# A fifth table moved from row gathers to one-hot matmul lookup, with lookups and transposes interleaved on TensorE and VectorE

A Trainium2 kernel in raw Bass, reviewed for correctness before it was run.

## The reference

~~~python
import numpy as np
import jax
import jax.numpy as jnp
def _softmax(x, axis=-1):
    return jax.nn.softmax(x, axis=axis)
def _gelu(x):
    return jax.nn.gelu(x, approximate=True)
def _silu(x):
    return jax.nn.silu(x)
def _sigmoid(x):
    return jax.nn.sigmoid(x)
def _layernorm(x, axis=-1, eps=1e-05):
    m = jnp.mean(x, axis=axis, keepdims=True)
    v = jnp.var(x, axis=axis, keepdims=True)
    return (x - m) / jnp.sqrt(v + eps)
def _scatter_add(tgt, idx, src, axis=0):
    return tgt.at[idx].add(src)
def _segment_sum(src, seg, n):
    return jax.ops.segment_sum(src, seg, n)
kernel_name = 'mk_dlrm_tower_d1_rec_r8_c88e78'
def setup_inputs(seed: int=0):
    np.random.seed(seed)
    _w = jnp.asarray
    def _rec_inputs():
        import jax
        import jax.numpy as jnp
        _tk = jax.random.key(seed)
        ids = jnp.stack([jax.random.randint(jax.random.fold_in(_tk, 200 + f), (2048,), 0, v, jnp.int32) for f, v in enumerate([1250, 1000, 125000, 1250, 1250, 1250, 12500, 1000, 12500, 12500, 1250, 1000, 12500, 1250, 1250, 1250, 1000, 1250, 1000, 1000, 12500, 1000, 1250, 1000, 1250, 1000])], axis=1)
        tbl_0 = 0.05 * jax.random.normal(jax.random.fold_in(_tk, 500 + 0), (1250, 128), jnp.float32)
        tbl_1 = 0.05 * jax.random.normal(jax.random.fold_in(_tk, 500 + 1), (1000, 128), jnp.float32)
        tbl_2 = 0.05 * jax.random.normal(jax.random.fold_in(_tk, 500 + 2), (125000, 128), jnp.float32)
        tbl_3 = 0.05 * jax.random.normal(jax.random.fold_in(_tk, 500 + 3), (1250, 128), jnp.float32)
        tbl_4 = 0.05 * jax.random.normal(jax.random.fold_in(_tk, 500 + 4), (1250, 128), jnp.float32)
        tbl_5 = 0.05 * jax.random.normal(jax.random.fold_in(_tk, 500 + 5), (1250, 128), jnp.float32)
        tbl_6 = 0.05 * jax.random.normal(jax.random.fold_in(_tk, 500 + 6), (12500, 128), jnp.float32)
        tbl_7 = 0.05 * jax.random.normal(jax.random.fold_in(_tk, 500 + 7), (1000, 128), jnp.float32)
        tbl_8 = 0.05 * jax.random.normal(jax.random.fold_in(_tk, 500 + 8), (12500, 128), jnp.float32)
        tbl_9 = 0.05 * jax.random.normal(jax.random.fold_in(_tk, 500 + 9), (12500, 128), jnp.float32)
        tbl_10 = 0.05 * jax.random.normal(jax.random.fold_in(_tk, 500 + 10), (1250, 128), jnp.float32)
        tbl_11 = 0.05 * jax.random.normal(jax.random.fold_in(_tk, 500 + 11), (1000, 128), jnp.float32)
        tbl_12 = 0.05 * jax.random.normal(jax.random.fold_in(_tk, 500 + 12), (12500, 128), jnp.float32)
        tbl_13 = 0.05 * jax.random.normal(jax.random.fold_in(_tk, 500 + 13), (1250, 128), jnp.float32)
        tbl_14 = 0.05 * jax.random.normal(jax.random.fold_in(_tk, 500 + 14), (1250, 128), jnp.float32)
        tbl_15 = 0.05 * jax.random.normal(jax.random.fold_in(_tk, 500 + 15), (1250, 128), jnp.float32)
        tbl_16 = 0.05 * jax.random.normal(jax.random.fold_in(_tk, 500 + 16), (1000, 128), jnp.float32)
        tbl_17 = 0.05 * jax.random.normal(jax.random.fold_in(_tk, 500 + 17), (1250, 128), jnp.float32)
        tbl_18 = 0.05 * jax.random.normal(jax.random.fold_in(_tk, 500 + 18), (1000, 128), jnp.float32)
        tbl_19 = 0.05 * jax.random.normal(jax.random.fold_in(_tk, 500 + 19), (1000, 128), jnp.float32)
        tbl_20 = 0.05 * jax.random.normal(jax.random.fold_in(_tk, 500 + 20), (12500, 128), jnp.float32)
        tbl_21 = 0.05 * jax.random.normal(jax.random.fold_in(_tk, 500 + 21), (1000, 128), jnp.float32)
        tbl_22 = 0.05 * jax.random.normal(jax.random.fold_in(_tk, 500 + 22), (1250, 128), jnp.float32)
        tbl_23 = 0.05 * jax.random.normal(jax.random.fold_in(_tk, 500 + 23), (1000, 128), jnp.float32)
        tbl_24 = 0.05 * jax.random.normal(jax.random.fold_in(_tk, 500 + 24), (1250, 128), jnp.float32)
        tbl_25 = 0.05 * jax.random.normal(jax.random.fold_in(_tk, 500 + 25), (1000, 128), jnp.float32)
        _rk = jax.random.fold_in(_tk, 7)
        r_bottom_output = -0.000520686 + 1.00062 * jax.random.normal(jax.random.fold_in(_rk, 101), (2048, 128), jnp.float32)
        W_top1 = 0.0456912 * jax.random.normal(jax.random.fold_in(_tk, 801), (479, 512), jnp.float32)
        W_top2 = 0.0441942 * jax.random.normal(jax.random.fold_in(_tk, 802), (512, 256), jnp.float32)
        W_top3 = 0.0625 * jax.random.normal(jax.random.fold_in(_tk, 803), (256, 1), jnp.float32)
        b_top1 = jnp.zeros((512,), jnp.float32)
        b_top2 = jnp.zeros((256,), jnp.float32)
        return (r_bottom_output, ids, tbl_0, tbl_1, tbl_2, tbl_3, tbl_4, tbl_5, tbl_6, tbl_7, tbl_8, tbl_9, tbl_10, tbl_11, tbl_12, tbl_13, tbl_14, tbl_15, tbl_16, tbl_17, tbl_18, tbl_19, tbl_20, tbl_21, tbl_22, tbl_23, tbl_24, tbl_25, W_top1, b_top1, W_top2, b_top2, W_top3)
    r_bottom_output, ids, tbl_0, tbl_1, tbl_2, tbl_3, tbl_4, tbl_5, tbl_6, tbl_7, tbl_8, tbl_9, tbl_10, tbl_11, tbl_12, tbl_13, tbl_14, tbl_15, tbl_16, tbl_17, tbl_18, tbl_19, tbl_20, tbl_21, tbl_22, tbl_23, tbl_24, tbl_25, W_top1, b_top1, W_top2, b_top2, W_top3 = _rec_inputs()
    def _L0_rec_setup():
        import jax, jax.numpy as jnp
        import numpy as np
        NUM_FEATURES = 27
        _TRIU_I, _TRIU_J = np.triu_indices(NUM_FEATURES, k=1)
        key = jax.random.key(seed)
        k1, k2 = jax.random.split(key)
        bottom_output = jax.random.normal(k1, (2048, 128), dtype=jnp.float32)
        embeddings = jax.random.normal(k2, (2048, 26, 128), dtype=jnp.float32)
        return {'bottom_output': bottom_output, 'embeddings': embeddings}
    _L0_rec_all = _L0_rec_setup()
    _L0_rec_in = {k: v for k, v in _L0_rec_all.items() if k in ()}
    del _L0_rec_all
    return {'r_bottom_output': r_bottom_output, 'ids': ids, 'tbl_0': tbl_0, 'tbl_1': tbl_1, 'tbl_2': tbl_2, 'tbl_3': tbl_3, 'tbl_4': tbl_4, 'tbl_5': tbl_5, 'tbl_6': tbl_6, 'tbl_7': tbl_7, 'tbl_8': tbl_8, 'tbl_9': tbl_9, 'tbl_10': tbl_10, 'tbl_11': tbl_11, 'tbl_12': tbl_12, 'tbl_13': tbl_13, 'tbl_14': tbl_14, 'tbl_15': tbl_15, 'tbl_16': tbl_16, 'tbl_17': tbl_17, 'tbl_18': tbl_18, 'tbl_19': tbl_19, 'tbl_20': tbl_20, 'tbl_21': tbl_21, 'tbl_22': tbl_22, 'tbl_23': tbl_23, 'tbl_24': tbl_24, 'tbl_25': tbl_25, 'W_top1': W_top1, 'b_top1': b_top1, 'W_top2': W_top2, 'b_top2': b_top2, 'W_top3': W_top3}
def reference(r_bottom_output, ids, tbl_0, tbl_1, tbl_2, tbl_3, tbl_4, tbl_5, tbl_6, tbl_7, tbl_8, tbl_9, tbl_10, tbl_11, tbl_12, tbl_13, tbl_14, tbl_15, tbl_16, tbl_17, tbl_18, tbl_19, tbl_20, tbl_21, tbl_22, tbl_23, tbl_24, tbl_25, W_top1, b_top1, W_top2, b_top2, W_top3):
    import jax
    import jax.numpy as jnp
    def _L0_rec_ref(bottom_output, embeddings):
        import jax, jax.numpy as jnp
        import numpy as np
        NUM_FEATURES = 27
        _TRIU_I, _TRIU_J = np.triu_indices(NUM_FEATURES, k=1)
        all_emb = jnp.concatenate([bottom_output[:, None, :], embeddings], axis=1)
        gram = jnp.einsum('bfd,bgd->bfg', all_emb, all_emb)
        return gram[:, _TRIU_I, _TRIU_J]
    e = jnp.stack([tbl_0[ids[:, 0]], tbl_1[ids[:, 1]], tbl_2[ids[:, 2]], tbl_3[ids[:, 3]], tbl_4[ids[:, 4]], tbl_5[ids[:, 5]], tbl_6[ids[:, 6]], tbl_7[ids[:, 7]], tbl_8[ids[:, 8]], tbl_9[ids[:, 9]], tbl_10[ids[:, 10]], tbl_11[ids[:, 11]], tbl_12[ids[:, 12]], tbl_13[ids[:, 13]], tbl_14[ids[:, 14]], tbl_15[ids[:, 15]], tbl_16[ids[:, 16]], tbl_17[ids[:, 17]], tbl_18[ids[:, 18]], tbl_19[ids[:, 19]], tbl_20[ids[:, 20]], tbl_21[ids[:, 21]], tbl_22[ids[:, 22]], tbl_23[ids[:, 23]], tbl_24[ids[:, 24]], tbl_25[ids[:, 25]]], axis=1)
    z = _L0_rec_ref(r_bottom_output, e)
    z = z.reshape(z.shape[0], -1)
    h = jnp.concatenate([z, r_bottom_output], axis=1)
    h = jnp.maximum(h @ W_top1 + b_top1, 0.0)
    h = jnp.maximum(h @ W_top2 + b_top2, 0.0)
    y = h @ W_top3
    return y
_drawn_inputs = setup_inputs
def setup_inputs(seed=0):
    import zlib
    import numpy as np
    out = dict(_drawn_inputs(seed))
    spreads = {'b_top1': (0.0, 0.1), 'b_top2': (0.0, 0.1)}
    factors = {}
    for name, (base, spread) in spreads.items():
        noise = np.random.default_rng([zlib.crc32(name.encode()), seed]).standard_normal(out[name].shape)
        drawn = base * np.exp(spread * noise) if base else spread * noise
        out[name] = jnp.asarray(drawn.astype(out[name].dtype))
    for name, factor in factors.items():
        out[name] = (out[name] * factor).astype(out[name].dtype)
    return out
~~~

## The kernel before

This version passed the check below.

~~~python
from contextlib import ExitStack
import numpy as np
import concourse.bass as bass
from concourse import mybir
ACT = mybir.ActivationFunctionType
ALU = mybir.AluOpType
F32 = mybir.dt.float32
BF16 = mybir.dt.bfloat16
I32 = mybir.dt.int32
P = 128
NUM_TABLES = 26
F = NUM_TABLES + 1
LOOKED_UP = (20, 22, 24, 26)
GATHERED = [f for f in range(1, F) if f not in LOOKED_UP]
GROUP = 4
PARTS = 3
def evenly_spaced(features, most):
    runs = []
    for f in features:
        run = runs[-1] if runs else []
        if run and len(run) < most and (len(run) == 1 or f - run[-1] == run[-1] - run[-2]):
            run.append(f)
        else:
            runs.append([f])
    return runs
GROUPS = evenly_spaced(GATHERED, GROUP)
NG = len(GROUPS)
NL = len(LOOKED_UP)
QUAD = 32
NQUAD = P // QUAD
HALVES = 2
PER_QUAD = P // HALVES // NQUAD
PAIR = 2 * P
CHUNKS = 3
TRIPLES = []
ZROWS = 0
for t in range(0, F - 1, CHUNKS):
    TRIPLES.append((t, t + 1, ZROWS, F - 1 - t))
    ZROWS += F - 1 - t
assert ZROWS <= P
def tower(nc, bottomT, ids, ids_rows, tables, W1, b1, W2, b2, W3, out):
    B = bottomT.shape[1]
    TILES = B // P
    NPAIR_TILES = B // PAIR
    H1, H2 = W1.shape[1], W2.shape[1]
    M1, M2 = H1 // P, H2 // P
    chunk_rows = [ZROWS] * CHUNKS + [P]
    NPAIRS = F * (F - 1) // 2
    V = tables[LOOKED_UP[0] - 1].shape[0]
    VCHUNKS = -(-V // P)
    VROWS = V // VCHUNKS
    assert VROWS * VCHUNKS == V and all(tables[f - 1].shape[0] == V for f in LOOKED_UP)
    PACKED = 16 * len(TRIPLES)
    with ExitStack() as ctx:
        def sb(name, shape, dt=F32):
            return ctx.enter_context(nc.sbuf_tensor(name, shape, dt))
        def sem(name):
            return ctx.enter_context(nc.semaphore(name))
        identity = sb("identity", [P, P])
        ids_all = sb("ids_all", [P, TILES + 1, NUM_TABLES], I32)
        ids_now = [sb(f"ids_now{p}", [P, NUM_TABLES], I32) for p in range(2)]
        rows = [sb(f"rows{p}", [P, F, P]) for p in range(2)]
        embT = sb("embT", [P, PAIR, F])
        row_number_i = sb("row_number_i", [P, VCHUNKS], I32)
        row_number = sb("row_number", [P, VCHUNKS])
        ids_wide = sb("ids_wide", [P, NL, B], I32)
        onehot = [sb(f"onehot{b}", [P, VCHUNKS, PAIR], BF16) for b in range(2)]
        parts = sb("parts", [P, NL, PARTS, VCHUNKS, P], BF16)
        bottom = sb("bottom", [P, B])
        gram = sb("gram", [P, F, PAIR])
        small = gram[0:VROWS].rearrange("p f s -> p (f s)")[:, 0:NL * VCHUNKS * P].rearrange(
            "p (n c d) -> p n c d", n=NL, c=VCHUNKS)
        z = sb("z", [P, CHUNKS, PAIR])
        w1 = sb("w1", [P, CHUNKS + 1, H1])
        w2 = sb("w2", [P, M1, H2])
        w3 = sb("w3", [P, M2])
        bias1 = sb("bias1", [P, M1])
        bias2 = sb("bias2", [P, M2])
        h1 = sb("h1", [P, M1, PAIR])
        h2 = sb("h2", [P, M2, PAIR])
        y = sb("y", [1, PAIR])
        turned = [ctx.enter_context(nc.psum_tensor(f"turned{b}", [P, GROUP, P], F32)) for b in range(2)]
        gram_ps = [ctx.enter_context(nc.psum_tensor(f"gram_ps{h}", [P, PER_QUAD, F], F32)) for h in range(HALVES)]
        looked_ps = [ctx.enter_context(nc.psum_tensor(f"looked_ps{b}", [P, 512], F32)) for b in range(2)]
        mlp_ps = [ctx.enter_context(nc.psum_tensor(f"mlp_ps{b}", [P, 512], F32)) for b in range(2)]
        y_ps = mlp_ps[0][0:1, 0:PAIR]
        ids_loaded = sem("ids_loaded")
        bottom_loaded = sem("bottom_loaded")
        weights_loaded = sem("weights_loaded")
        identity_zero = sem("identity_zero")
        identity_ready = sem("identity_ready")
        pad_ready = sem("pad_ready")
        ids_staged = sem("ids_staged")
        tile_begun = sem("tile_begun")
        gathered = [[sem(f"gathered{p}_{g}") for g in range(NG)] for p in range(2)]
        group_turned = sem("group_turned")
        group_placed = sem("group_placed")
        bottom_placed = sem("bottom_placed")
        wide_loaded = sem("wide_loaded")
        rest_loaded = sem("rest_loaded")
        numbers_made = sem("numbers_made")
        numbers_ready = sem("numbers_ready")
        small_loaded = [sem(f"small_loaded{n}") for n in range(NL)]
        part_cast = [sem(f"part_cast{k}") for k in range(PARTS)]
        rest_left = [sem(f"rest_left{k}") for k in range(PARTS - 1)]
        onehot_built = sem("onehot_built")
        looked_up = sem("looked_up")
        lookup_placed = sem("lookup_placed")
        w1_zero = sem("w1_zero")
        gram_done = sem("gram_done")
        gram_moved = sem("gram_moved")
        z_packed = sem("z_packed")
        h1_done = sem("h1_done")
        h1_ready = sem("h1_ready")
        h2_done = sem("h2_done")
        h2_ready = sem("h2_ready")
        y_done = sem("y_done")
        y_ready = sem("y_ready")
        y_stored = sem("y_stored")
        WEIGHT_LOADS = F - 1 + 1 + 4
        LAST = NPAIR_TILES - 1
        def uses_before(i, n):
            if n >= 2:
                return NL * i + n - 1
            return NL * i - (NL - n) % 2
        block = ctx.enter_context(nc.Block())
        @block.sync
        def _(sp):
            sp.dma_start(ids_all[:, 0:TILES, :], ids.rearrange("(t p) f -> p t f", p=P)).then_inc(ids_loaded, 16)
            for n in range(NL):
                sp.dma_start(ids_wide[:, n, 0:PAIR], ids_rows[n:n + 1, 0:PAIR].to_broadcast([P, PAIR])).then_inc(wide_loaded, 16)
            sp.dma_start(bottom[:], bottomT).then_inc(bottom_loaded, 16)
            sp.wait_ge(w1_zero, 1)
            w1_row = 0
            for f in range(F - 1):
                first_f, first_g, row, n = TRIPLES[f // CHUNKS]
                row += f + 1 - first_g
                n = F - 1 - f
                sp.dma_start(w1[row:row + n, f - first_f, :], W1[w1_row:w1_row + n, :]).then_inc(weights_loaded, 16)
                w1_row += n
            sp.dma_start(w1[:, CHUNKS, :], W1[NPAIRS:NPAIRS + P, :]).then_inc(weights_loaded, 16)
            for n in range(NL):
                sp.dma_start(ids_wide[:, n, PAIR:B], ids_rows[n:n + 1, PAIR:B].to_broadcast([P, B - PAIR])).then_inc(rest_loaded, 16)
            def pack(b, moved, at=0, width=PAIR, first=False):
                if not first:
                    sp.wait_ge(h1_done, M1 * b)
                sp.wait_ge(gram_moved, HALVES * moved)
                for f, g, row, n in TRIPLES:
                    sp.dma_start(z[row:row + n, :, at:at + width],
                                 gram[g:g + n, f:f + CHUNKS, at:at + width]).then_inc(z_packed, 16)
            pack(0, 2, first=True)
            with sp.Fori(1, LAST) as i:
                pack(i, 2 * i + 2)
            pack(LAST, TILES - 1, 0, P)
            pack(LAST + 1, TILES, P, P)
        @block.gpsimd
        def _(pool):
            pool.memset(identity[:], 0.0).then_inc(identity_zero, 1)
            pool.wait_ge(identity_zero, 1)
            pool.affine_select(out=identity[:], in_=identity[:], compare_op=ALU.not_equal, fill=1.0, base=0,
                               pattern=[[-1, P]], channel_multiplier=1).then_inc(identity_ready, 1)
            pool.iota(row_number_i[:], pattern=[[VROWS, VCHUNKS]], base=0, channel_multiplier=1).then_inc(numbers_made, 1)
            def gather(i, p, first):
                if not first:
                    pool.wait_ge(group_turned, NG * (2 * i + p - 1))
                pool.wait_ge(ids_staged, 2 * i + p + 1)
                pool.sem_inc(tile_begun, 1)
                for g, features in enumerate(GROUPS):
                    for f in features:
                        pool.indirect_dma_start(
                            rows[p][:, f, :], None, tables[f - 1],
                            bass.IndirectOffsetOnAxis(ap=ids_now[p][:, f - 1:f], axis=0),
                        ).then_inc(gathered[p][g], 16)
            for p in range(2):
                gather(0, p, True)
            with pool.Fori(1, NPAIR_TILES) as i:
                for p in range(2):
                    gather(i, p, False)
        @block.tensor
        def _(pe):
            def look_up(i, first):
                for n in range(NL):
                    if first:
                        pe.wait_ge(part_cast[PARTS - 1], n + 1)
                    pe.wait_ge(onehot_built, NL * i + n + 1)
                    if not (first and n < 2):
                        pe.wait_ge(lookup_placed, uses_before(i, n))
                    for c in range(VCHUNKS):
                        for part in range(PARTS):
                            mm = pe.matmul(looked_ps[n % 2][:, 0:PAIR], parts[0:VROWS, n, part, c, :],
                                           onehot[n % 2][0:VROWS, c, :], start=(c == 0 and part == 0),
                                           stop=(c == VCHUNKS - 1 and part == PARTS - 1))
                    mm.then_inc(looked_up, 1)
            def turn(i, p, first):
                for g, features in enumerate(GROUPS):
                    b = (NG * p + g) % 2
                    pe.wait_ge(gathered[p][g], 16 * len(features) * (i + 1))
                    if not (first and NG * p + g < 2):
                        pe.wait_ge(group_placed, NG * (2 * i + p) + g - 1)
                    for k, f in enumerate(features):
                        mm = pe.transpose(turned[b][:, k, :], rows[p][:, f, :], identity[:])
                    mm.then_inc(group_turned, 1)
            def grams(i, p, first):
                pe.wait_ge(group_placed, NG * (2 * i + p + 1))
                pe.wait_ge(bottom_placed, i + 1)
                pe.wait_ge(lookup_placed, NL * (i + 1))
                for h in range(HALVES):
                    if not (first and p == 0):
                        pe.wait_ge(gram_moved, HALVES * (2 * i + p - 1) + h + 1)
                    for q in range(PER_QUAD):
                        for c in range(NQUAD):
                            e = embT[:, P * p + (h * NQUAD + c) * PER_QUAD + q, :]
                            mm = pe.matmul(gram_ps[h][QUAD * c:QUAD * c + F, q, :], e, e, start=True, stop=True)
                    mm.then_inc(gram_done, 1)
            def mlp(j, column, width=PAIR, at=0, first=False):
                pe.wait_ge(z_packed, PACKED * (j + 1))
                for m in range(M1):
                    if m == 0 and not first:
                        pe.wait_ge(y_ready, j)
                    if m >= 2:
                        pe.wait_ge(h1_ready, M1 * j + m - 1)
                    for k, n in enumerate(chunk_rows):
                        x = z[0:n, k, at:at + width] if k < CHUNKS else bottom[:, bass.ds(column, width)]
                        mm = pe.matmul(mlp_ps[m % 2][:, 0:width], w1[0:n, k, P * m:P * m + P], x,
                                       start=(k == 0), stop=(k == CHUNKS))
                    mm.then_inc(h1_done, 1)
                for m in range(M2):
                    for k in range(M1):
                        if m == 0:
                            pe.wait_ge(h1_ready, M1 * j + max(k + 1, M1 - 1))
                        mm = pe.matmul(mlp_ps[m % 2][:, 0:width], w2[:, k, P * m:P * m + P], h1[:, k, 0:width],
                                       start=(k == 0), stop=(k == M1 - 1))
                    mm.then_inc(h2_done, 1)
                for k in range(M2):
                    pe.wait_ge(h2_ready, M2 * j + k + 1)
                    mm = pe.matmul(y_ps[:, 0:width], w3[:, k:k + 1], h2[:, k, 0:width], start=(k == 0), stop=(k == M2 - 1))
                mm.then_inc(y_done, 1)
            pe.wait_ge(identity_ready, 1)
            look_up(0, True)
            for p in range(2):
                turn(0, p, True)
                grams(0, p, True)
            pe.wait_ge(weights_loaded, 16 * WEIGHT_LOADS)
            pe.wait_ge(bottom_loaded, 16)
            look_up(1, False)
            turn(1, 0, False)
            grams(1, 0, False)
            mlp(0, 0, first=True)
            turn(1, 1, False)
            grams(1, 1, False)
            with pe.Fori(2, LAST) as i:
                look_up(i, False)
                turn(i, 0, False)
                grams(i, 0, False)
                mlp(i - 1, PAIR * (i - 1))
                turn(i, 1, False)
                grams(i, 1, False)
            look_up(LAST, False)
            turn(LAST, 0, False)
            grams(LAST, 0, False)
            mlp(LAST - 1, PAIR * (LAST - 1))
            mlp(LAST, B - PAIR, P, 0)
            turn(LAST, 1, False)
            grams(LAST, 1, False)
            mlp(LAST + 1, B - P, P, P)
        @block.vector
        def _(dve):
            def stage_ids(t, slot):
                dve.tensor_copy(ids_now[slot][:], ids_all[:, bass.ds(t, 1), :].rearrange("p a f -> p (a f)")).then_inc(ids_staged, 1)
            def build_onehot(i, n, first):
                if not (first and n < 2):
                    dve.wait_ge(looked_up, uses_before(i, n))
                for c in range(VCHUNKS):
                    ins = dve.tensor_scalar(onehot[n % 2][:, c, :], ids_wide[:, n, bass.ds(PAIR * i, PAIR)],
                                            row_number[:, c:c + 1], None, ALU.is_equal)
                ins.then_inc(onehot_built, 1)
            def place_bottom(i, first):
                if not first:
                    dve.wait_ge(gram_done, 2 * HALVES * i)
                dve.tensor_copy(embT[:, :, 0], bottom[:, bass.ds(PAIR * i, PAIR)]).then_inc(bottom_placed, 1)
            def place(i, p, first):
                if not first:
                    dve.wait_ge(gram_done, HALVES * (2 * i + p - 1))
                for g, features in enumerate(GROUPS):
                    n = len(features)
                    step = features[1] - features[0] if n > 1 else 1
                    dve.wait_ge(group_turned, NG * (2 * i + p) + g + 1)
                    dve.tensor_copy(embT[:, P * p:P * p + P, features[0]:features[-1] + 1:step],
                                    turned[(NG * p + g) % 2][:, 0:n, :].rearrange("p f s -> p s f"),
                                    ).then_inc(group_placed, 1)
            def subtract_part(n, part):
                dve.wait_ge(part_cast[part], n + 1)
                dve.tensor_tensor(small[:, n], small[:, n], parts[0:VROWS, n, part], ALU.subtract
                                  ).then_inc(rest_left[part], 1)
            dve.memset(ids_all[:, TILES, :], 0).then_inc(pad_ready, 1)
            dve.wait_ge(ids_loaded, 16)
            stage_ids(0, 0)
            dve.wait_ge(pad_ready, 1)
            stage_ids(1, 1)
            dve.wait_ge(numbers_made, 1)
            dve.tensor_copy(row_number[:], row_number_i[:]).then_inc(numbers_ready, 1)
            dve.memset(w1[:], 0.0).then_inc(w1_zero, 1)
            subtract_part(0, 0)
            dve.wait_ge(numbers_ready, 1)
            dve.wait_ge(wide_loaded, 16 * NL)
            for n in range(NL):
                if n + 1 < NL:
                    subtract_part(n + 1, 0)
                build_onehot(0, n, True)
                subtract_part(n, 1)
            dve.wait_ge(bottom_loaded, 16)
            place_bottom(0, True)
            place(0, 0, True)
            stage_ids(2, 0)
            place(0, 1, True)
            dve.wait_ge(rest_loaded, 16 * NL)
            with dve.Fori(1, NPAIR_TILES) as i:
                stage_ids(2 * i + 1, 1)
                for n in range(NL):
                    build_onehot(i, n, False)
                place_bottom(i, False)
                place(i, 0, False)
                stage_ids(2 * i + 2, 0)
                place(i, 1, False)
        @block.scalar
        def _(act):
            def place_lookup(i, n):
                act.wait_ge(looked_up, NL * i + n + 1)
                act.copy(embT[:, :, LOOKED_UP[n]], looked_ps[n % 2][:, 0:PAIR]).then_inc(lookup_placed, 1)
            def place_lookups(i):
                act.wait_ge(gram_done, 2 * HALVES * i)
                for n in range(NL):
                    place_lookup(i, n)
            def cast_part(n, part):
                if part == 0:
                    act.wait_ge(small_loaded[n], 16)
                else:
                    act.wait_ge(rest_left[part - 1], n + 1)
                act.copy(parts[0:VROWS, n, part], small[:, n]).then_inc(part_cast[part], 1)
            for n, f in enumerate(LOOKED_UP):
                act.dma_start(small[:, n], tables[f - 1].rearrange("(c p) d -> p c d", p=VROWS)
                              ).then_inc(small_loaded[n], 16)
            act.dma_start(w2[:], W2.rearrange("(k p) n -> p k n", p=P)).then_inc(weights_loaded, 16)
            for tile, dram in ((w3, W3), (bias1, b1), (bias2, b2)):
                act.dma_start(tile[:], dram).then_inc(weights_loaded, 16)
            cast_part(0, 0)
            cast_part(1, 0)
            for n in range(NL):
                cast_part(n, 1)
                if n + 2 < NL:
                    cast_part(n + 2, 0)
                cast_part(n, 2)
                if n > 0:
                    place_lookup(0, n - 1)
            place_lookup(0, NL - 1)
            def move_gram(i, p, first):
                if p == 0 and not first:
                    act.wait_ge(z_packed, PACKED * i)
                for h in range(HALVES):
                    act.wait_ge(gram_done, HALVES * (2 * i + p) + h + 1)
                    for c in range(NQUAD):
                        s = P * p + (h * NQUAD + c) * PER_QUAD
                        ins = act.copy(gram[0:F, :, s:s + PER_QUAD],
                                       gram_ps[h][QUAD * c:QUAD * c + F, :, :].rearrange("f s g -> f g s"))
                    ins.then_inc(gram_moved, 1)
            def mlp(j, column, width=PAIR, first=False):
                for m in range(M1):
                    act.wait_ge(h1_done, M1 * j + m + 1)
                    if m == 0 and not first:
                        act.wait_ge(h2_done, M2 * j)
                    act.activation(h1[:, m, 0:width], mlp_ps[m % 2][:, 0:width], ACT.Relu,
                                   bias=bias1[:, m:m + 1]).then_inc(h1_ready, 1)
                for m in range(M2):
                    act.wait_ge(h2_done, M2 * j + m + 1)
                    if m == 0 and not first:
                        act.wait_ge(y_done, j)
                    act.activation(h2[:, m, 0:width], mlp_ps[m % 2][:, 0:width], ACT.Relu,
                                   bias=bias2[:, m:m + 1]).then_inc(h2_ready, 1)
                act.wait_ge(y_done, j + 1)
                if not first:
                    act.wait_ge(y_stored, 16 * j)
                act.copy(y[:, 0:width], y_ps[:, 0:width]).then_inc(y_ready, 1)
                act.wait_ge(y_ready, j + 1)
                act.dma_start(out[:, bass.ds(column, width)], y[:, 0:width]).then_inc(y_stored, 16)
            for p in range(2):
                move_gram(0, p, True)
            act.wait_ge(weights_loaded, 16 * WEIGHT_LOADS)
            place_lookups(1)
            move_gram(1, 0, False)
            mlp(0, 0, first=True)
            move_gram(1, 1, False)
            with act.Fori(2, LAST) as i:
                place_lookups(i)
                move_gram(i, 0, False)
                mlp(i - 1, PAIR * (i - 1))
                move_gram(i, 1, False)
            place_lookups(LAST)
            move_gram(LAST, 0, False)
            mlp(LAST - 1, PAIR * (LAST - 1))
            mlp(LAST, B - PAIR, P)
            move_gram(LAST, 1, False)
            mlp(LAST + 1, B - P, P)
            act.wait_ge(y_stored, 16 * (LAST + 2))
def kernel(**inputs):
    import concourse.bacc as bacc
    from concourse.bass_utils import run_bass_kernel_spmd
    nc = bacc.Bacc("TRN2", target_bir_lowering=False, num_devices=1)
    arrays = {}
    def dram(name, a):
        arrays[name] = np.ascontiguousarray(a)
        return nc.dram_tensor(name, arrays[name].shape, mybir.dt.from_np(arrays[name].dtype), kind="ExternalInput").ap()
    bottomT = dram("bottomT", np.asarray(inputs["r_bottom_output"]).T)
    ids = dram("ids", inputs["ids"])
    ids_rows = dram("ids_rows", np.asarray(inputs["ids"]).T[[f - 1 for f in LOOKED_UP]])
    tables = [dram(f"tbl_{n}", inputs[f"tbl_{n}"]) for n in range(NUM_TABLES)]
    W1 = dram("W1", inputs["W_top1"])
    b1 = dram("b1", np.asarray(inputs["b_top1"]).reshape(-1, P).T)
    W2 = dram("W2", inputs["W_top2"])
    b2 = dram("b2", np.asarray(inputs["b_top2"]).reshape(-1, P).T)
    W3 = dram("W3", np.asarray(inputs["W_top3"]).reshape(-1, P).T)
    B = arrays["ids"].shape[0]
    out = nc.dram_tensor("out", (1, B), F32, kind="ExternalOutput").ap()
    tower(nc, bottomT, ids, ids_rows, tables, W1, b1, W2, b2, W3, out)
    r = run_bass_kernel_spmd(nc, [arrays], core_ids=[0])
    return np.asarray(r.results[0]["out"]).reshape(B, 1)
~~~

## The change

The change moves feature 17 (a 1000-row table) from per-row indirect gathers to the one-hot matmul path, so five tables are looked up and 21 are gathered. It splits `look_up`, `turn` and `place` into single steps. Lookups can then alternate with the first tile's transposes, and the second tile's transposes can fill the places in `mlp` where TensorE would wait for activations. VectorE's loop is reordered to match, building later one-hots between placements.

~~~diff
--- before.py
+++ after.py
@@ -9,9 +9,9 @@
 I32 = mybir.dt.int32
 P = 128
 NUM_TABLES = 26
 F = NUM_TABLES + 1
-LOOKED_UP = (20, 22, 24, 26)
+LOOKED_UP = (17, 20, 22, 24, 26)
 GATHERED = [f for f in range(1, F) if f not in LOOKED_UP]
 GROUP = 4
 PARTS = 3
 def evenly_spaced(features, most):
@@ -177,31 +177,35 @@
                 for p in range(2):
                     gather(i, p, False)
         @block.tensor
         def _(pe):
-            def look_up(i, first):
-                for n in range(NL):
-                    if first:
-                        pe.wait_ge(part_cast[PARTS - 1], n + 1)
-                    pe.wait_ge(onehot_built, NL * i + n + 1)
-                    if not (first and n < 2):
-                        pe.wait_ge(lookup_placed, uses_before(i, n))
-                    for c in range(VCHUNKS):
-                        for part in range(PARTS):
-                            mm = pe.matmul(looked_ps[n % 2][:, 0:PAIR], parts[0:VROWS, n, part, c, :],
-                                           onehot[n % 2][0:VROWS, c, :], start=(c == 0 and part == 0),
-                                           stop=(c == VCHUNKS - 1 and part == PARTS - 1))
-                    mm.then_inc(looked_up, 1)
-            def turn(i, p, first):
-                for g, features in enumerate(GROUPS):
-                    b = (NG * p + g) % 2
-                    pe.wait_ge(gathered[p][g], 16 * len(features) * (i + 1))
-                    if not (first and NG * p + g < 2):
-                        pe.wait_ge(group_placed, NG * (2 * i + p) + g - 1)
-                    for k, f in enumerate(features):
-                        mm = pe.transpose(turned[b][:, k, :], rows[p][:, f, :], identity[:])
-                    mm.then_inc(group_turned, 1)
-            def grams(i, p, first):
+            def look_up(i, n, first=False):
+                if first:
+                    pe.wait_ge(part_cast[PARTS - 1], n + 1)
+                pe.wait_ge(onehot_built, NL * i + n + 1)
+                if not (first and n < 2):
+                    pe.wait_ge(lookup_placed, uses_before(i, n))
+                for c in range(VCHUNKS):
+                    for part in range(PARTS):
+                        mm = pe.matmul(looked_ps[n % 2][:, 0:PAIR], parts[0:VROWS, n, part, c, :],
+                                       onehot[n % 2][0:VROWS, c, :], start=(c == 0 and part == 0),
+                                       stop=(c == VCHUNKS - 1 and part == PARTS - 1))
+                mm.then_inc(looked_up, 1)
+            def turn(i, p, g, first=False):
+                b = (NG * p + g) % 2
+                pe.wait_ge(gathered[p][g], 16 * len(GROUPS[g]) * (i + 1))
+                if not (first and NG * p + g < 2):
+                    pe.wait_ge(group_placed, NG * (2 * i + p) + g - 1)
+                for k, f in enumerate(GROUPS[g]):
+                    mm = pe.transpose(turned[b][:, k, :], rows[p][:, f, :], identity[:])
+                mm.then_inc(group_turned, 1)
+            def look_up_and_turn(i):
+                for n in range(max(NL, NG)):
+                    if n < NL:
+                        look_up(i, n)
+                    if n < NG:
+                        turn(i, 0, n)
+            def grams(i, p, first=False):
                 pe.wait_ge(group_placed, NG * (2 * i + p + 1))
                 pe.wait_ge(bottom_placed, i + 1)
                 pe.wait_ge(lookup_placed, NL * (i + 1))
                 for h in range(HALVES):
@@ -211,9 +215,9 @@
                         for c in range(NQUAD):
                             e = embT[:, P * p + (h * NQUAD + c) * PER_QUAD + q, :]
                             mm = pe.matmul(gram_ps[h][QUAD * c:QUAD * c + F, q, :], e, e, start=True, stop=True)
                     mm.then_inc(gram_done, 1)
-            def mlp(j, column, width=PAIR, at=0, first=False):
+            def mlp(j, column, width=PAIR, at=0, i=None, first=False):
                 pe.wait_ge(z_packed, PACKED * (j + 1))
                 for m in range(M1):
                     if m == 0 and not first:
                         pe.wait_ge(y_ready, j)
@@ -223,52 +227,55 @@
                         x = z[0:n, k, at:at + width] if k < CHUNKS else bottom[:, bass.ds(column, width)]
                         mm = pe.matmul(mlp_ps[m % 2][:, 0:width], w1[0:n, k, P * m:P * m + P], x,
                                        start=(k == 0), stop=(k == CHUNKS))
                     mm.then_inc(h1_done, 1)
+                    if i is not None:
+                        turn(i, 1, m)
                 for m in range(M2):
                     for k in range(M1):
                         if m == 0:
                             pe.wait_ge(h1_ready, M1 * j + max(k + 1, M1 - 1))
                         mm = pe.matmul(mlp_ps[m % 2][:, 0:width], w2[:, k, P * m:P * m + P], h1[:, k, 0:width],
                                        start=(k == 0), stop=(k == M1 - 1))
                     mm.then_inc(h2_done, 1)
+                    if i is not None and m < M2 - 1:
+                        turn(i, 1, M1 + m)
                 for k in range(M2):
                     pe.wait_ge(h2_ready, M2 * j + k + 1)
                     mm = pe.matmul(y_ps[:, 0:width], w3[:, k:k + 1], h2[:, k, 0:width], start=(k == 0), stop=(k == M2 - 1))
                 mm.then_inc(y_done, 1)
+                if i is not None:
+                    for g in range(M1 + M2 - 1, NG):
+                        turn(i, 1, g)
             pe.wait_ge(identity_ready, 1)
-            look_up(0, True)
+            for n in range(NL):
+                look_up(0, n, True)
             for p in range(2):
-                turn(0, p, True)
+                for g in range(NG):
+                    turn(0, p, g, True)
                 grams(0, p, True)
             pe.wait_ge(weights_loaded, 16 * WEIGHT_LOADS)
             pe.wait_ge(bottom_loaded, 16)
-            look_up(1, False)
-            turn(1, 0, False)
-            grams(1, 0, False)
-            mlp(0, 0, first=True)
-            turn(1, 1, False)
-            grams(1, 1, False)
+            look_up_and_turn(1)
+            grams(1, 0)
+            mlp(0, 0, i=1, first=True)
+            grams(1, 1)
             with pe.Fori(2, LAST) as i:
-                look_up(i, False)
-                turn(i, 0, False)
-                grams(i, 0, False)
-                mlp(i - 1, PAIR * (i - 1))
-                turn(i, 1, False)
-                grams(i, 1, False)
-            look_up(LAST, False)
-            turn(LAST, 0, False)
-            grams(LAST, 0, False)
+                look_up_and_turn(i)
+                grams(i, 0)
+                mlp(i - 1, PAIR * (i - 1), i=i)
+                grams(i, 1)
+            look_up_and_turn(LAST)
+            grams(LAST, 0)
             mlp(LAST - 1, PAIR * (LAST - 1))
-            mlp(LAST, B - PAIR, P, 0)
-            turn(LAST, 1, False)
-            grams(LAST, 1, False)
+            mlp(LAST, B - PAIR, P, 0, i=LAST)
+            grams(LAST, 1)
             mlp(LAST + 1, B - P, P, P)
         @block.vector
         def _(dve):
             def stage_ids(t, slot):
                 dve.tensor_copy(ids_now[slot][:], ids_all[:, bass.ds(t, 1), :].rearrange("p a f -> p (a f)")).then_inc(ids_staged, 1)
-            def build_onehot(i, n, first):
+            def build_onehot(i, n, first=False):
                 if not (first and n < 2):
                     dve.wait_ge(looked_up, uses_before(i, n))
                 for c in range(VCHUNKS):
                     ins = dve.tensor_scalar(onehot[n % 2][:, c, :], ids_wide[:, n, bass.ds(PAIR * i, PAIR)],
@@ -277,18 +284,18 @@
             def place_bottom(i, first):
                 if not first:
                     dve.wait_ge(gram_done, 2 * HALVES * i)
                 dve.tensor_copy(embT[:, :, 0], bottom[:, bass.ds(PAIR * i, PAIR)]).then_inc(bottom_placed, 1)
-            def place(i, p, first):
-                if not first:
+            def place(i, p, g, first=False):
+                if g == 0 and not first:
                     dve.wait_ge(gram_done, HALVES * (2 * i + p - 1))
-                for g, features in enumerate(GROUPS):
-                    n = len(features)
-                    step = features[1] - features[0] if n > 1 else 1
-                    dve.wait_ge(group_turned, NG * (2 * i + p) + g + 1)
-                    dve.tensor_copy(embT[:, P * p:P * p + P, features[0]:features[-1] + 1:step],
-                                    turned[(NG * p + g) % 2][:, 0:n, :].rearrange("p f s -> p s f"),
-                                    ).then_inc(group_placed, 1)
+                features = GROUPS[g]
+                n = len(features)
+                step = features[1] - features[0] if n > 1 else 1
+                dve.wait_ge(group_turned, NG * (2 * i + p) + g + 1)
+                dve.tensor_copy(embT[:, P * p:P * p + P, features[0]:features[-1] + 1:step],
+                                turned[(NG * p + g) % 2][:, 0:n, :].rearrange("p f s -> p s f"),
+                                ).then_inc(group_placed, 1)
             def subtract_part(n, part):
                 dve.wait_ge(part_cast[part], n + 1)
                 dve.tensor_tensor(small[:, n], small[:, n], parts[0:VROWS, n, part], ALU.subtract
                                   ).then_inc(rest_left[part], 1)
@@ -309,20 +316,27 @@
                 build_onehot(0, n, True)
                 subtract_part(n, 1)
             dve.wait_ge(bottom_loaded, 16)
             place_bottom(0, True)
-            place(0, 0, True)
+            for g in range(NG):
+                place(0, 0, g, True)
             stage_ids(2, 0)
-            place(0, 1, True)
+            for g in range(NG):
+                place(0, 1, g, True)
             dve.wait_ge(rest_loaded, 16 * NL)
             with dve.Fori(1, NPAIR_TILES) as i:
                 stage_ids(2 * i + 1, 1)
-                for n in range(NL):
-                    build_onehot(i, n, False)
+                build_onehot(i, 0)
+                build_onehot(i, 1)
                 place_bottom(i, False)
-                place(i, 0, False)
+                for n in range(max(NL, NG)):
+                    if n < NG:
+                        place(i, 0, n)
+                    if n + 2 < NL:
+                        build_onehot(i, n + 2)
                 stage_ids(2 * i + 2, 0)
-                place(i, 1, False)
+                for g in range(NG):
+                    place(i, 1, g)
         @block.scalar
         def _(act):
             def place_lookup(i, n):
                 act.wait_ge(looked_up, NL * i + n + 1)
~~~

## The check

The check is the build for the chip, then a run in the instruction-level simulator with its race detector on. The run must end, and the outputs must be finite and agree with the reference within bounds. The ways it can end:

A. it passes
B. a data race: two accesses to the same memory (SBUF, PSUM or DRAM) that nothing orders, a PSUM bank conflict among them
C. a semaphore race: a wait that different increments can meet, or an increment or clear that is not ordered with a wait and can change what the wait sees
D. deadlock or hang: instructions wait on each other for ever, whether the build finds the cycle, the simulator stops, or the run times out
E. NaN or inf turns up in an output or on the way
F. wrong values: finite, but they differ from the reference by more than the check allows
G. a read of memory that was never written or still holds another tile's data, or an access out of bounds
H. the build refuses the kernel: no space, an operand or instruction that the hardware rules do not allow, or a check of the builder such as low-precision accumulation
I. the chip stops the program with an error

## The review, before the run

**Derived constants.** `tbl_16`, `tbl_19`, `tbl_21`, `tbl_23` and `tbl_25` all have 1000 rows, so `VROWS`=125, `VCHUNKS`=8 and the assert holds. `GROUPS` becomes four runs of four, then [18,19] and [21,23,25]. `NG` stays 6, and the slices `18:20:1` and `21:26:2` select exactly those features. Bottom, groups and lookups together cover all 27 columns of `embT`.

**Space.** `small` needs 5·8·128 = 5120 of gram's 6912 floats. `parts` grows to 30720 bytes and `ids_wide` to 40960. The total is about 196,256 bytes per partition against roughly 208 KiB usable, per the Trainium skill's SBUF page. PSUM still uses eight banks.

**Least trusted: `uses_before` with odd `NL`.** Buffers go by `n % 2`. With `NL`=5, lookup (i,0) reuses buffer 0 straight after (i-1,4), so it needs a count of 5i. `return NL * i - (NL - n) % 2` gives 5i-1, one short. For n=1 it gives 5i where 5i-1 would do. Each user of the weak wait needs another ordering:
- `looked_ps[0]`, PE write against Act's read for (i-1,4): PE has already run `grams(i-1, ·)`, which waits `lookup_placed >= NL * (i + 1)` with i-1 substituted, i.e. 5i. Closed, including i=1 after `grams(0, p, True)`.
- `onehot[0]`, DVE write against PE's read for (i-1,4): DVE finished `place(i-1, 1, 5)`, which waits `group_turned` ≥ 12i. That increment comes from `turn(i-1, 1, 5)`, which PE issues after every lookup of pair i-1. PE matmuls complete in program order, and the parent already relies on this by putting the increment only on the last matmul of a chain. Closed.
- For n≥2, `NL * i + n - 1` is exactly the previous use.

**Turn coverage.** In `mlp` with `i`, M1=4 gives g=0..3, `m < M2 - 1` gives g=4, and `range(M1 + M2 - 1, NG)` gives g=5. Each group is turned once, in order. Tile (1,1) goes in `mlp(0, 0, i=1, first=True)`, the loop handles 2..6, and `mlp(LAST, ..., i=LAST)` handles the last. `mlp(LAST - 1)` correctly has none. `turned` has its own banks, and no accumulation group is open in the bank a turn writes.

**Deadlock, steady trip.** PE alternates `look_up(i,n)` and `turn(i,0,n)`. DVE builds one-hots 0 and 1, then places group n and builds n+2.
- build(i,2) needs `looked_up` ≥ 5i+1, which look_up(i,0) supplies before turn(i,0,0).
- look_up(i,2) needs `lookup_placed` ≥ 5i+1 from Act, which waits only for `gram_done` ≥ 4i and that lookup.
- turn(i,0,2) needs place(i,0,0), which precedes build(i,2) on DVE.
- The later steps repeat this pattern.
- turn(i,1,g) inside `mlp(i-1)` waits for gathers, whose ids are staged at the top of DVE's trip, and for places that never wait on Act. No cycle.

**Deadlock, prologue.** Act casts (n,1), (n+2,0), (n,2), then places n-1. DVE does subtract(n+1,0), build n, subtract(n,1). Traced for n=0..4: `cast_part(4,0)` comes at Act's n=2, before DVE's subtract(4,0) at n=3. build(0,4) needs `looked_up` ≥ 3, which look_up(0,2) gives once place_lookup(0,0) has run at Act's n=1. It ends.

**Reuse in flight.**
- `embT`: the `gram_done` wait now runs at g==0 only, which covers later groups on the same in-order engine.
- `ids_now[0]` is restaged after all six groups of (i,0) are placed, hence after their gathers.
- `small` aliases `gram`: before `move_gram(0, ...)` Act waits for `looked_up` ≥ 5 in its last `place_lookup(0, ·)`, which PE gives only after waiting for the last cast, and the last cast waits on DVE's last subtract.
- `rows` and `turned` waits use the same counts as the parent.

**Counts.** `wide_loaded` and `rest_loaded` scale with `NL`. The gathered counts use `16 * len(GROUPS[g])`, matching Pool's increments. `weights_loaded` is 31 loads, unchanged.

**Numerics.** The extra table uses the same three-way bf16 split and fp32 PSUM sum as its neighbours.

Chances: A 91%, B 3%, C 1%, D 2%, E 0.3%, F 1%, G 0.4%, H 1%, I 0.3%.
Forecast: A

## The result

The version passed the check.

## Which parts matter

Each of these was run through the same check:

- the change without its part at lines 13 to 13 (from `LOOKED_UP = (20, 22, 24, 26)`) of the kernel before: passed the check

## Why

The version passed, and it also passed with only `LOOKED_UP = (20, 22, 24, 26)` restored. The interleaved schedule therefore holds with four looked-up tables and with five. Five tables under the old, uninterleaved order was not run.

**The count in `uses_before`.** Buffers alternate by `n % 2`, and `return NL * i - (NL - n) % 2` has its parity the wrong way round for n=0 and n=1.
- With `NL`=4 it gives 4i for n=0, where 4i-1 would do, and 4i-1 for n=1, where 4i is needed. The n=0 wait comes first on the same engine and covers n=1.
- With `NL`=5 it gives 5i-1 for n=0, where lookup (i-1,4) demands 5i, and 5i for n=1. No earlier wait inside the lookup steps of that trip covers the short one.

Two other lines do.
- On TensorE, `pe.wait_ge(lookup_placed, NL * (i + 1))` in `grams` for pair i-1 has already waited for 5i. ScalarE has then read `looked_ps[0]` before `look_up(i, 0)` writes it.
- On VectorE, the last `place` of pair i-1 waited for `group_turned` at 12i through `NG * (2 * i + p) + g + 1`. TensorE issues that transpose after `look_up(i - 1, 4)`. Per the PSUM page of the Trainium skill, matmuls complete in program order, so `onehot[0]` has been read.

In the loop's pairs the earlier placements from `place(i - 1, 0, 4)` on cover it too, since `turn(i - 1, 0, 4)` follows `look_up(i - 1, 4)`. `build_onehot(i, 0)` moved ahead of that placement would expose the short count (not run).

**The interleaving on two engines.** TensorE runs `look_up(i, n)` and then `turn(i, 0, n)`. VectorE builds one-hots 0 and 1 first, then does `place(i, 0, n)` followed by `build_onehot(i, n + 2)`. Each lookup therefore finds its one-hot made before VectorE stops for the transpose behind it.

Without the first two one-hots, and with `build_onehot(i, n)` after `place(i, 0, n)`, VectorE's `place(i, 0, 0)` would stand before `build_onehot(i, 0)`, and TensorE's `look_up(i, 0)` before `turn(i, 0, 0)`. VectorE would wait for the transpose, and TensorE for the one-hot, for ever (not run).

**Turns inside `mlp`.** With M1=4, M2=2 and `NG`=6, the three call sites give g=0..3, g=4 and g=5, each once and in order. These turns wait for gathers and for VectorE's places. Those places wait for `group_turned` and for `gram_done` of the previous pair, and for nothing that the interrupted `mlp` has still to produce. Had `mlp(LAST - 1, ...)` also been given `i=LAST`, the last tile's groups would have been turned twice, the second time under `group_placed` waits that were already met (not run).

**The split `place`.** The wait is now under `if g == 0 and not first:`, and VectorE is in order. In the loop, `place_bottom` has already waited for `2 * HALVES * i`, which is at least as strong, so `embT` is free in any case.

**Shapes.** Moving feature 17 leaves six groups, the last two being [18,19] and [21,23,25]. `tbl_16` has 1000 rows, so the size assert holds. `small` takes 5120 of the 6912 floats per partition that `gram` offers.

**What stays unsettled.** No run isolates the short wait, so the two covering lines rest on reading the code. Whether the interleaving saves time is not shown either.

## On a chip

The cover for `onehot[0]` needs matmuls to complete in program order on the chip; the Trainium skill's PSUM page states that they do. Nothing shown tells whether the interleaving keeps TensorE busier there.

## The review in hindsight

The forecast was right. The deciding step was working `uses_before` out with `NL`=5, finding "5i-1, one short", and then looking for another ordering at each of the two users instead of calling a race. It named `grams` for `looked_ps[0]` and `place(i-1, 1, 5)` for `onehot[0]`, and both hold by the code.

One gap, which does not change the outcome. The review treats the short count as a matter of "odd `NL`". The same formula is also one short with `NL`=4, for n=1, where the n=0 wait ahead of it hides the error. Seeing this would have shown that the parity is swapped in general.

For `embT` the `g == 0` wait it credits is enough; `place_bottom`, earlier in the trip, already waits for as much.

## What to carry to other kernels

When a count that sets buffer parity changes, put the new number into every closed-form wait and compare it with the previous user of the same buffer. A passing parent may have hidden a swapped parity behind a stronger wait next to it. If a wait comes out short, look for an earlier wait on the same engine that implies the missing increment before calling it a race. When two engines' steps are interleaved, check that the producer stays ahead of each wait that stands before its next step.
